# A change to a kernel

A Trainium2 kernel in raw Bass. Each change is traced through the code before it is run; then its result is given, and at the end why.

## The inputs

From the reference program:

~~~python
kernel_name = 'mk_seq_preln_d1_jaxref_r4_8f208d'
~~~

The reference program's inputs, by name, type and shape:

~~~text
L0_attn_x: float32 [2, 2048, 256]
L0_attn_W: float32 [256, 1024]
L0_attn_b: float32 [1024]
L0_attn_input_bias: float32 [256]
L0_attn_scale: float32 [256]
L0_ffn_ln_gamma: float32 [256]
L0_ffn_ln_beta: float32 [256]
L0_ffn_fc1_q: int32 [256, 1024]
L0_ffn_fc1_scales: float32 [2, 1024]
L0_ffn_fc1_bias: float32 [1024]
L0_ffn_fc2_q: int32 [1024, 256]
L0_ffn_fc2_scales: float32 [8, 256]
L0_ffn_fc2_bias: float32 [256]
~~~

## The kernel

This version passes the check below. Parts that the changes do not touch are left out, as marked.

~~~python
from contextlib import ExitStack
import concourse.bass as bass
from concourse import mybir
F32 = mybir.dt.float32
F32R = mybir.dt.float32r
I32 = mybir.dt.int32
ALU = mybir.AluOpType
ACT = mybir.ActivationFunctionType
P = 128
SEQS, STEPS, D = 2, 2048, 256
GATES, F = 4 * D, 1024
T = 512
TT = T // P
CHUNKS = SEQS * STEPS // T
KD = D // P
KF = F // P
GJ = GATES // P
CAP = 10.0
EPS_N, EPS_RMS, EPS_LN = 1e-6, 1e-8, 1e-5
ZERO_POINT = 128.0
GATE_ORDER = [0, 1, 2, 3, 6, 7, 4, 5]
Z_SOONER = [0, 1, 4, 5, 2, 3, 6, 7]
I_TILES, F_TILES, Z_TILES, O_TILES = (0, 1), (2, 3), (4, 5), (6, 7)
COL_B, COL_IB, COL_GAMMA, COL_BETA, COL_B1 = 0, GJ, GJ + KD, GJ + 2 * KD, GJ + 3 * KD
COLS = COL_B1 + KF
XBUFS = 5
YBUFS = 4
TINY = 2.0 ** -60
IDLE_PASSES = 16
def at(c, per, k):
    return per * c + k
def tile_of(c, j):
    return Z_SOONER[j] if c == 3 else j
def exists(c):
    return 0 <= c < CHUNKS
def layer(nc, x, w_gates, cols, scale_row, fc1_q, fc1_scale_cols, fc2_q, fc2_scales, b2_row, out):
    x_view = x.rearrange("s (c t p) d -> s c p t d", t=TT, p=P)
    out_view = out.rearrange("s (c t p) d -> s c p t d", t=TT, p=P)
    with ExitStack() as ctx:
        def sb(name, shape, dt=F32):
            return ctx.enter_context(nc.sbuf_tensor(name, shape, dt))
        def ps(name, shape):
            return ctx.enter_context(nc.psum_tensor(name, shape, F32))
        def sem(name):
            return ctx.enter_context(nc.semaphore(name))
        wg_hi = sb("wg_hi", [P, KD, GATES], F32R)
        wg_lo = sb("wg_lo", [P, KD, GATES], F32R)
# ... lines 48 to 51 left out
        wg_raw = sb("wg_raw", [P, KD, GATES])
# ... lines 53 to 69 left out
        rows = sb("rows", [P, XBUFS, TT, D])
        xn = sb("xn", [P, TT, D])
# ... lines 72 to 84 left out
        bn1 = sb("bn1", [P, TT, 6])
        mv1 = sb("mv1", [P, TT, 2])
        ve1 = sb("ve1", [P, 2, TT])
        nm1 = sb("nm1", [P, 2, TT])
        r1 = sb("r1", [P, 2, TT])
        nr1 = sb("nr1", [P, 2, TT])
# ... lines 91 to 100 left out
        minus_half = sb("minus_half", [P, TT])
# ... lines 102 to 104 left out
        def z_bank(u):
            return z_ps[:, u].rearrange("p n d -> p (n d)")
        def gate_bank(c, j):
            if c == 1 and j in Z_TILES:
                return z_bank(j - Z_TILES[0])
            if c == 3 and j < 4:
                return mm_ps[:, 2 + j % 2]
            return mm_ps[:, (j + 2) % 4 if c == 2 or (c == 1 and j in O_TILES) else j % 4]
        def fc1_bank(c, j):
            if c == 0 and j in (4, 5):
                return z_bank(j - 4)
            return mm_ps[:, j % 4 if c > 0 else j % 6]
        def fc2_out(c, n):
            if c == CHUNKS - 1 and n == TT - 1:
                return mm_ps[:, 0, 0:D]
            return z_ps[:, n // 2, n % 2]
        def xt(c):
            if c == 1:
                return [y_hi[:, 0:KD], y_lo[:, 0:KD]]
            return [y_more[:, 0:KD], y_more[:, KD:2 * KD]] if c == 3 else [xt_hi[:], xt_lo[:]]
        def y_high_of(c, j):
            if c != CHUNKS - 2:
                return y_hi[:, j]
            return (wg_hi if j < 4 else wg_lo)[:, j % 4 // 2, j % 2 * T:j % 2 * T + T]
        def y_low_of(c, j):
            if c != CHUNKS - 2:
                return y_lo[:, j]
            if j < 4:
                return (xt_hi if j < 2 else xt_lo)[:, j % 2]
            return y_more[:, j - 4]
        ident_ready, half_ready, zeros_ready = sem("ident_ready"), sem("half_ready"), sem("zeros_ready")
        wg_in = [sem(f"wg_in{k}") for k in range(KD)]
        q1_in, q2_in, s1_in, s2_in, col_in, row_in, b2_in = (sem(n) for n in (
            "q1_in", "q2_in", "s1_in", "s2_in", "col_in", "row_in", "b2_in"))
        bias_ready, b2_halved, carry_zeroed = sem("bias_ready"), sem("b2_halved"), sem("carry_zeroed")
        wg_split_hi, wg_split_lo = sem("wg_split_hi"), sem("wg_split_lo")
        w1_scaled, w1_rounded, w1_ready = sem("w1_scaled"), sem("w1_rounded"), sem("w1_ready")
        unit_step, ratio_step, share_ready = sem("unit_step"), sem("ratio_step"), sem("share_ready")
        ratio_spread, share_spread = sem("ratio_spread"), sem("share_spread")
        w2_scaled, w2_rounded, w2_ready = (sem(n) for n in ("w2_scaled", "w2_rounded", "w2_ready"))
        w1_negated = sem("w1_negated")
        beta_w1, b1_ready = sem("beta_w1"), sem("b1_ready")
        x_half_landed = sem("x_half_landed")
        x_landed = [sem(f"x_landed{b}") for b in range(XBUFS)]
        out_landed = [sem(f"out_landed{u}") for u in range(2)]
        ln1_stat, ln1_r, xn_done = sem("ln1_stat"), sem("ln1_r"), sem("xn_done")
        xt_ready, xt_hi_done, xt_lo_done = sem("xt_ready"), sem("xt_hi_done"), sem("xt_lo_done")
        pre_done, gate_done = sem("pre_done"), sem("gate_done")
        i_ready, iz_ready = sem("i_ready"), sem("iz_ready")
        max_done, den_done, num_done, carried = (sem(n) for n in ("max_done", "den_done", "num_done", "carried"))
        denom_ready, recip_done = sem("denom_ready"), sem("recip_done")
        oc_ready = sem("oc_ready")
        newton_done, h_done, ht_ready = sem("newton_done"), sem("h_done"), sem("ht_ready")
        sq_done, ms_ready, rrms_ready = sem("sq_done"), sem("ms_ready"), sem("rrms_ready")
        hs_done, x1_done = sem("hs_done"), sem("x1_done")
        ln2_stat, ln2_r, g_done = sem("ln2_stat"), sem("ln2_r"), sem("g_done")
        base_r, base_done = sem("base_r"), sem("base_done")
        biased = [sem(f"biased{u}") for u in range(2)]
        gt_ready, gt_hi_done, gt_lo_done = sem("gt_ready"), sem("gt_hi_done"), sem("gt_lo_done")
        fc1_done, silu_done = sem("fc1_done"), sem("silu_done")
        y_hi_done, y_lo_done = sem("y_hi_done"), sem("y_lo_done")
        fc2_done, final_done = sem("fc2_done"), sem("final_done")
        block = ctx.enter_context(nc.Block())
        @block.sync
        def _(sp):
            def load_x(c):
                if c >= XBUFS:
                    for u in range(2):
                        sp.wait_ge(out_landed[u], at(c - XBUFS, 16, 16))
                sp.dma_start(rows[:, c % XBUFS], x_view[c % SEQS, c // SEQS]).then_inc(x_landed[c % XBUFS], 16)
            sp.dma_start(rows[:, 0, 0:2], x_view[0, 0, :, 0:2]).then_inc(x_half_landed, 16)
            sp.dma_start(wg_raw[:, 0], w_gates[0:P, :]).then_inc(wg_in[0], 16)
            sp.dma_start(col[:], cols).then_inc(col_in, 16)
            load_x(1)
            load_x(2)
            sp.dma_start(q1[:], fc1_q.rearrange("(k p) f -> p k f", p=P)).then_inc(q1_in, 16)
            sp.dma_start(scale_bc[:], scale_row.partition_broadcast(P)).then_inc(row_in, 16)
            sp.dma_start(q2[:], fc2_q.rearrange("(k p) f -> p k f", p=P)).then_inc(q2_in, 16)
            sp.wait_ge(wg_split_lo, KD)
            sp.dma_start(s2, fc2_scales.partition_broadcast(P)).then_inc(s2_in, 16)
            sp.dma_start(b2_bc[:], b2_row.partition_broadcast(P)).then_inc(b2_in, 16)
            load_x(3)
            load_x(4)
            for c in range(CHUNKS):
                for u in range(2 if c < CHUNKS - 1 else 1):
                    sp.wait_ge(final_done, at(c, 2, u + 1))
                    sp.dma_start(out_view[c % SEQS, c // SEQS, :, 2 * u:2 * u + 2],
                                 rows[:, c % XBUFS, 2 * u:2 * u + 2]).then_inc(out_landed[u], 16)
                if exists(c + XBUFS):
                    load_x(c + XBUFS)
            c = CHUNKS - 1
            for n in range(2, TT):
                sp.wait_ge(final_done, at(c, 2, n))
                sp.dma_start(out_view[c % SEQS, c // SEQS, :, n], rows[:, c % XBUFS, n]).then_inc(out_landed[1], 16)
            sp.wait_ge(out_landed[0], 16 * CHUNKS)
            sp.wait_ge(out_landed[1], 16 * (CHUNKS + 1))
        @block.tensor
        def _(pe):
            def three_passes(dst, w_pair, w_at, a_pair, a_at, start, stop):
                (wh, wl), (ah, al) = w_pair, a_pair
                pe.matmul(dst, wh[w_at], ah[a_at], start=start, stop=False)
                pe.matmul(dst, wh[w_at], al[a_at], start=False, stop=False)
                return pe.matmul(dst, wl[w_at], ah[a_at], start=False, stop=stop)
            def gates(c, tiles):
                x_hi, x_lo = xt(c)
                for j in tiles:
                    if c == 1 and j in Z_TILES:
                        pe.wait_ge(w1_scaled, 1)
                    elif c == 1 and j in O_TILES:
                        pe.wait_ge(gate_done, at(1, 8, j - 5))
                    elif c == 3 and j < 2:
                        pe.wait_ge(gate_done, at(2, 8, j + 5))
                    elif c == 3 and j < 4:
                        pe.wait_ge(silu_done, at(0, 8, j + 1))
                    elif c == 3 and j < 6:
                        pe.wait_ge(silu_done, at(0, 8, j + 3))
                    elif j >= 4:
                        pe.wait_ge(gate_done, at(c, 8, j - 3))
                    elif c >= 3:
                        pe.wait_ge(silu_done, at(c - 3, 8, j + 5))
                    elif c == 2 and j < 2:
                        pe.wait_ge(gate_done, at(1, 8, j + 3))
                    elif c >= 1:
                        pe.wait_ge(gate_done, at(c - 1, 8, j + 5))
                    dst = gate_bank(c, j)
                    f = slice(GATE_ORDER[tile_of(c, j)] * P, GATE_ORDER[tile_of(c, j)] * P + P)
                    if j > 0:
                        for k in range(KD):
                            ins = three_passes(dst, (wg_hi, wg_lo), (slice(None), k, f), (x_hi, x_lo),
                                               (slice(None), k), k == 0, k == KD - 1)
                        ins.then_inc(pre_done, 1)
                        continue
                    for k in range(KD):
                        pe.wait_ge(xt_hi_done, at(c, 2, k + 1))
                        pe.matmul(dst, wg_hi[:, k, f], x_hi[:, k], start=(k == 0), stop=False)
                        pe.matmul(dst, wg_lo[:, k, f], x_hi[:, k], start=False, stop=False)
                    for k in range(KD):
                        pe.wait_ge(xt_lo_done, at(c, 2, k + 1))
                        ins = pe.matmul(dst, wg_hi[:, k, f], x_lo[:, k], start=False, stop=(k == KD - 1))
                    ins.then_inc(pre_done, 1)
            def first_two_gates():
                x_hi, x_lo = xt(0)
                f = [slice(GATE_ORDER[j] * P, GATE_ORDER[j] * P + P) for j in range(2)]
                for k in range(KD):
                    pe.wait_ge(xt_hi_done, k + 1)
                    pe.wait_ge(wg_split_hi, k + 1)
                    for j in range(2):
                        pe.matmul(gate_bank(0, j), wg_hi[:, k, f[j]], x_hi[:, k], start=(k == 0), stop=False)
                    pe.wait_ge(wg_split_lo, k + 1)
                    for j in range(2):
                        pe.matmul(gate_bank(0, j), wg_lo[:, k, f[j]], x_hi[:, k], start=False, stop=False)
# ... lines 256 to 293 left out
            def fc2_block(c, n, k):
                dst, rows_of = fc2_out(c, n), slice(n * P, n * P + P)
                hi, lo = y_high_of(c, k)[:, rows_of], y_low_of(c, k)[:, rows_of]
                pe.matmul(dst, hi, w2_hi[:, k], start=(k == 0), stop=False)
                pe.matmul(dst, hi, w2_lo[:, k], start=False, stop=False)
                return pe.matmul(dst, lo, w2_hi[:, k], start=False, stop=(k == KF - 1))
            def fc2(c, tiles, blocks=range(KF)):
                for n in tiles:
                    u = n // 2
                    if n % 2 == 0:
                        pe.wait_ge(final_done, at(c - 1, 2, u + 1))
                    for k in blocks:
                        if n == 0:
                            pe.wait_ge(y_lo_done, at(c, 8, k + 1))
                        ins = fc2_block(c, n, k)
                    if blocks[-1] == KF - 1 and (n % 2 or (c == CHUNKS - 1 and n == 2)):
                        ins.then_inc(fc2_done, 1)
# ... lines 311 to 323 left out
            def fc2_both(c):
                for k in range(KF):
                    for u in range(2):
                        if k == 0:
                            pe.wait_ge(final_done, at(c - 1, 2, u + 1))
                        if u == 0:
                            pe.wait_ge(y_lo_done, at(c, 8, k + 1))
                        fc2_block(c, 2 * u, k)
            def x_turned(c):
                pe.wait_ge(xn_done, at(c, 4, 4))
                for k in range(KD):
                    if c in (1, 2):
                        pe.wait_ge(xt_lo_done, at(c - 1, 2, k + 1))
                    elif c == 3:
                        pe.wait_ge(hs_done, at(0, 4, 2 * k + 2))
                    elif c > 3:
                        pe.wait_ge(gt_lo_done, at(c - 3, 2, k + 1))
                    for n in range(TT):
                        ins = pe.transpose(t_ps[:, k, n * P:(n + 1) * P], xn[:, n, k * P:(k + 1) * P], ident[:])
                    ins.then_inc(xt_ready, 1)
            def g_turned(c):
                pe.wait_ge(g_done, at(c, 4, 4))
                for k in range(KD):
                    if c == 0:
                        pe.wait_ge(xt_lo_done, at(3, 2, k + 1))
                    else:
                        pe.wait_ge(hs_done, at(c, 4, 2 * k + 2))
                    for n in range(TT):
                        ins = pe.transpose(t_ps[:, k, n * P:(n + 1) * P], g[:, n, k * P:(k + 1) * P], ident[:])
                    ins.then_inc(gt_ready, 1)
# ... lines 354 to 366 left out
            def shifted_bias(tiles):
                pe.wait_ge(w1_scaled, KD)
                for j in tiles:
                    for k in range(KD):
                        f = slice(j * P, (j + 1) * P)
                        ins = pe.matmul(z_ps[:, 1, 0, j:j + 1], w1_f[:, f] if k else w1_hi[:, 0, f].bitcast(F32),
                                        col[:, COL_BETA + k:COL_BETA + k + 1], start=(k == 0), stop=(k == KD - 1))
                if tiles[-1] == KF - 1:
                    ins.then_inc(beta_w1, 1)
            def idle_passes(count):
                for _ in range(count):
                    pe.matmul(mm_ps[:, 3], gt_hi[:, 0, 0:P], gt_hi[:, 0], start=True, stop=True)
            def spread(of):
                for j in range(KF):
                    ins = pe.transpose(z_bank(j // 4)[:, j % 4 * P:j % 4 * P + P], of[:, j:j + 1].to_broadcast([P, P]),
                                       ident[:])
                return ins
# ... lines 384 to 386 left out
            for n in range(TT):
                pe.wait_ge(xn_done, n + 1)
                for k in range(KD):
                    ins = pe.transpose(t_ps[:, k, n * P:(n + 1) * P], xn[:, n, k * P:(k + 1) * P], ident[:])
                    if n == TT - 1:
                        ins.then_inc(xt_ready, 1)
            first_two_gates()
            gates(0, range(2, 6))
# ... lines 395 to 461 left out
        def _(act):
            def capped(c):
                return xn[:].rearrange("p t d -> p (t d)").rearrange("p (k m) -> p k m", m=T) if c == 3 else rec[c % 2][:, 1]
            def gates(c, tiles):
                s = c % 2
                for j in tiles:
                    if c >= 2 and j == (2 if c == 3 else 0):
                        act.wait_ge(h_done, at(c - 2, 1, 1))
                    act.wait_ge(pre_done, at(c, 8, j + 1))
                    m = tile_of(c, j)
                    bias, tile = gate_bias[:, m:m + 1], gate_bank(c, j)
                    if m in I_TILES:
                        ins = act.activation(capped(c)[:, m], tile, ACT.Tanh, bias=bias, scale=1.0 / CAP)
                    elif m in F_TILES:
                        ins = act.activation(f_gate[:, s, m - 2], tile, ACT.Sigmoid, bias=bias, scale=-1.0)
                    elif m in Z_TILES:
                        ins = act.activation(rec[s][:, 2, m - 4], tile, ACT.Tanh, bias=bias)
                    else:
                        ins = act.activation(o_gate[:, s, m - 6], tile, ACT.Sigmoid, bias=bias)
                    ins.then_inc(gate_done, 1)
            def exp_i(c):
                act.wait_ge(gate_done, at(c, 8, 2))
                act.activation(rec[c % 2][:, 1], capped(c), ACT.Exp, scale=CAP).then_inc(i_ready, 1)
            def reciprocal(c):
                r = rec[c % 2][:, 1]
                act.wait_ge(denom_ready, at(c, 1, 1))
                act.activation(r, rec[c % 2][:, 0], ACT.Ln).then_inc(recip_done, 1)
                act.wait_ge(recip_done, at(c, 2, 1))
                act.activation(r, r, ACT.Exp, scale=-1.0).then_inc(recip_done, 1)
            def x_normalised(c, tiles=range(TT)):
                act.wait_ge(ln1_r, at(c, 2, 2))
                act.wait_ge(xt_ready, at(c - 1, 2, 2))
                if c == 4:
                    act.wait_ge(i_ready, at(3, 1, 1))
                for n in tiles:
                    act.activation(xn[:, n], rows[:, c % XBUFS, n], ACT.Identity, bias=nr1[:, c % 2, n:n + 1],
                                   scale=r1[:, c % 2, n:n + 1]).then_inc(xn_done, 1)
            def x_high(c):
                if c == 2:
                    act.wait_ge(pre_done, at(0, 8, 8))
                elif c == 4:
                    act.wait_ge(pre_done, at(2, 8, 8))
                elif c >= 5:
                    act.wait_ge(pre_done, at(c - 1, 8, 8))
                for k in range(KD):
                    act.wait_ge(xt_ready, at(c, 2, k + 1))
                    act.activation(xt(c)[0][:, k], t_ps[:, k], ACT.Copy).then_inc(xt_hi_done, 1)
            def g_high(c):
                for k in range(KD):
                    act.wait_ge(gt_ready, at(c, 2, k + 1))
                    act.activation(gt_hi[:, k], t_ps[:, k], ACT.Copy,
                                   scale=col[:, COL_GAMMA + k:COL_GAMMA + k + 1]).then_inc(gt_hi_done, 1)
            def square_sums(c):
                for n in range(TT):
                    if n % 2 == 0:
                        act.wait_ge(ht_ready, at(c, 2, n // 2 + 1))
                    act.activation(g[:, n], t_ps[:, n // 2, n % 2 * D:n % 2 * D + D], ACT.Square,
                                   accum_out=sumsq[:, c % 2, n:n + 1]).then_inc(sq_done, 1)
            def g_normalised(c):
                act.wait_ge(ln2_r, at(c, 2, 2))
                for n in range(TT):
                    act.activation(g[:, n], rows[:, c % XBUFS, n], ACT.Identity, bias=nr2[:, 1, n:n + 1],
                                   scale=r2[:, 1, n:n + 1]).then_inc(g_done, 1)
            def silu_alone(c, tiles):
                for j in tiles:
                    act.wait_ge(fc1_done, at(c, 8, j + 1))
                    if c >= 1 or j >= YBUFS:
                        act.wait_ge(y_lo_done, at(c, 8, j + 1 - YBUFS))
                    act.activation(y[:, j % YBUFS], fc1_bank(c, j), ACT.Silu, bias=b1_all[:, j:j + 1],
                                   scale=unit[:, j:j + 1]).then_inc(silu_done, 1)
            def silu(c, tiles):
                for j in tiles:
                    act.wait_ge(fc1_done, at(c, 8, j + 1))
                    if c >= 1 or j >= YBUFS:
                        act.wait_ge(y_lo_done, at(c, 8, j + 1 - YBUFS))
                    act.activation(y[:, j % YBUFS], fc1_bank(c, j), ACT.Silu, bias=b1_all[:, j:j + 1],
                                   scale=unit[:, j:j + 1]).then_inc(silu_done, 1)
                    act.wait_ge(silu_done, at(c, 8, j + 1))
                    act.activation(y_high_of(c, j), y[:, j % YBUFS], ACT.Copy).then_inc(y_hi_done, 1)
            act.dma_start(rows[:, 0, 2:TT], x_view[0, 0, :, 2:TT]).then_inc(x_landed[0], 16)
            act.dma_start(wg_raw[:, 1], w_gates[P:2 * P, :]).then_inc(wg_in[1], 16)
            act.preload_act_table_set("sigmoid_and_others")
            for k in range(KD):
                act.wait_ge(wg_in[k], 16)
                act.activation(wg_hi[:, k], wg_raw[:, k], ACT.Copy).then_inc(wg_split_hi, 1)
            x_high(0)
            act.wait_ge(bias_ready, 3)
            gates(0, I_TILES)
            act.preload_act_table_set("natural_log_exp_and_others")
            exp_i(0)
            act.preload_act_table_set("sigmoid_and_others")
            gates(0, F_TILES)
            gates(0, range(4, 6))
            x_high(1)
            gates(0, range(6, GJ))
            x_normalised(2)
            gates(1, I_TILES)
            act.preload_act_table_set("natural_log_exp_and_others")
# ... lines 560 to 566 left out
            act.wait_ge(w1_scaled, 1)
            act.activation(w1_hi[:, 1], w1_f, ACT.Copy).then_inc(w1_rounded, 1)
            x_normalised(3)
            gates(2, range(2, 5))
            x_high(3)
# ... lines 572 to 576 left out
            for u in range(2):
                half = slice(u * KF // 2, (u + 1) * KF // 2)
                act.activation(w2_hi[:, half], w2_f[:, half], ACT.Copy).then_inc(w2_rounded, 1)
            act.preload_act_table_set("natural_log_exp_and_others")
            exp_i(2)
# ... lines 582 to 585 left out
            for j in range(2):
                act.wait_ge(silu_done, at(0, 8, j + 1))
                act.activation(y_hi[:, j], y[:, j], ACT.Copy).then_inc(y_hi_done, 1)
            silu(0, range(2, 4))
            silu_alone(0, range(4, KF))
            square_sums(1)
            gates(3, range(2, 4))
            for j in range(4, KF):
                act.wait_ge(silu_done, at(0, 8, j + 1))
                act.activation(y_hi[:, j], y[:, j % YBUFS], ACT.Copy).then_inc(y_hi_done, 1)
            act.preload_act_table_set("sigmoid_and_others")
            gates(3, range(4, GJ))
# ... lines 598 to 644 left out
            reciprocal(7)
            act.preload_act_table_set("silu_and_others")
            silu(6, range(0, 2))
            square_sums(7)
            silu(6, range(2, KF))
            g_normalised(7)
            g_high(7)
            silu(7, range(KF))
        @block.vector
        def _(dve):
            def ln1_sums(c):
                b = c % XBUFS
                if c == 0:
                    dve.wait_ge(x_half_landed, 16)
                else:
                    dve.wait_ge(x_landed[b], at(c // XBUFS, 16, 16))
                for n in range(TT):
                    if c == 0 and n == 2:
                        dve.wait_ge(x_landed[0], 16)
                    dve.bn_stats(bn1[:, n], rows[:, b, n]).then_inc(ln1_stat, 1)
            def ln1_means(c):
                s = c % 2
                dve.wait_ge(ln1_stat, at(c, 10, TT))
                for n in range(TT):
                    dve.bn_aggr(mv1[:, n], bn1[:, n]).then_inc(ln1_stat, 1)
                dve.wait_ge(ln1_stat, at(c, 10, 2 * TT))
                if c >= 2:
                    dve.wait_ge(ln1_r, at(c - 2, 2, 2))
                dve.tensor_scalar(ve1[:, s], mv1[:, :, 1], EPS_LN, None, ALU.add).then_inc(ln1_stat, 1)
                dve.tensor_scalar(nm1[:, s], mv1[:, :, 0], -1.0, None, ALU.mult).then_inc(ln1_stat, 1)
            def ln1(c):
                ln1_sums(c)
                ln1_means(c)
            def x_normalised(c):
                dve.wait_ge(ln1_r, at(c, 2, 2))
                if c >= 1:
                    dve.wait_ge(xt_ready, at(c - 1, 2, 2))
                for n in range(TT):
                    dve.tensor_scalar(xn[:, n], rows[:, c % XBUFS, n], r1[:, c % 2, n:n + 1], nr1[:, c % 2, n:n + 1],
                                      ALU.mult, ALU.add).then_inc(xn_done, 1)
            def x_low(c):
                for k in range(KD):
                    dve.wait_ge(xt_hi_done, at(c, 2, k + 1))
                    dve.tensor_tensor(xt(c)[1][:, k], t_ps[:, k], xt(c)[0][:, k].bitcast(F32), ALU.subtract
                                      ).then_inc(xt_lo_done, 1)
            def g_low(c):
                for k in range(KD):
                    dve.wait_ge(gt_hi_done, at(c, 2, k + 1))
                    dve.scalar_tensor_tensor(out=gt_lo[:, k], in0=t_ps[:, k],
                                             scalar=col[:, COL_GAMMA + k:COL_GAMMA + k + 1],
                                             in1=gt_hi[:, k].bitcast(F32), op0=ALU.mult, op1=ALU.subtract
                                             ).then_inc(gt_lo_done, 1)
            def maximum(c, blocks):
                s = c % 2
                dve.wait_ge(i_ready, at(c, 1, 1))
                dve.wait_ge(gate_done, at(c, 8, 6 if c == 3 else 4))
                if c >= 2:
                    dve.wait_ge(ht_ready, at(c - 2, 2, 2))
                    dve.wait_ge(carried, at(c - 2, 2, 2))
                else:
                    dve.wait_ge(carry_zeroed, 2)
                for k in blocks:
                    dve.tensor_tensor_scan(rec[s][:, 0, k], f_gate[:, s, k], rec[s][:, 1, k], carry[:, s, 0, k:k + 1],
                                           ALU.mult, ALU.max).then_inc(max_done, 1)
            def denominators(c, blocks):
                s = c % 2
                dve.wait_ge(iz_ready, at(c, 1, 1))
                for k in blocks:
                    dve.tensor_tensor_scan(rec[s][:, 1, k], f_gate[:, s, k], rec[s][:, 1, k], carry[:, s, 1, k:k + 1],
                                           ALU.mult, ALU.add).then_inc(den_done, 1)
            def divisor(c):
                s = c % 2
                dve.wait_ge(max_done, at(c, 2, 2))
                dve.wait_ge(den_done, at(c, 2, 2))
                dve.tensor_copy(carry[:, s, 0:2], rec[s][:, 0:2, :, T - 1]).then_inc(carried, 1)
                dve.wait_ge(carried, at(c, 2, 1))
                dve.scalar_tensor_tensor(out=rec[s][:, 0], in0=rec[s][:, 0], scalar=EPS_N, in1=rec[s][:, 1],
                                         op0=ALU.mult, op1=ALU.add).then_inc(denom_ready, 1)
            def numerators(c, blocks=range(KD)):
                s = c % 2
                for k in blocks:
                    dve.tensor_tensor_scan(rec[s][:, 2, k], f_gate[:, s, k], rec[s][:, 2, k], carry[:, s, 2, k:k + 1],
                                           ALU.mult, ALU.add).then_inc(num_done, 1)
                if blocks[-1] < KD - 1:
                    return
                dve.wait_ge(num_done, at(c, 2, 2))
                dve.tensor_copy(carry[:, s, 2], rec[s][:, 2, :, T - 1]).then_inc(carried, 1)
            def input_times_z(c):
                r = rec[c % 2]
                dve.wait_ge(i_ready, at(c, 1, 1))
                dve.wait_ge(gate_done, at(c, 8, 6))
                dve.tensor_tensor(r[:, 2], r[:, 2], r[:, 1], ALU.mult).then_inc(iz_ready, 1)
            def o_times_c(c):
                oc = rec[c % 2][:, 2]
                dve.wait_ge(carried, at(c, 2, 2))
                dve.wait_ge(gate_done, at(c, 8, 8))
                dve.tensor_tensor(oc, oc, o_gate[:, c % 2], ALU.mult).then_inc(oc_ready, 1)
            def newton(c):
                d = rec[c % 2][:, 0]
                dve.wait_ge(recip_done, at(c, 2, 2))
                dve.tensor_tensor(d, d, rec[c % 2][:, 1], ALU.mult).then_inc(newton_done, 1)
            def refined(c):
                v = rec[c % 2][:, 1]
                dve.wait_ge(newton_done, at(c, 2, 1))
                dve.scalar_tensor_tensor(out=v, in0=rec[c % 2][:, 0], scalar=2.0, in1=v, op0=ALU.subtract,
                                         op1=ALU.mult, reverse0=True).then_inc(newton_done, 1)
            def h(c):
                dve.wait_ge(newton_done, at(c, 2, 2))
                dve.wait_ge(oc_ready, at(c, 1, 1))
                dve.tensor_tensor(rec[c % 2][:, 0], rec[c % 2][:, 1], rec[c % 2][:, 2], ALU.mult).then_inc(h_done, 1)
            def mean_square(c):
                dve.wait_ge(sq_done, at(c, 4, 4))
                dve.tensor_scalar(meansq[:, c % 2], sumsq[:, c % 2], 1.0 / D, EPS_RMS, ALU.mult, ALU.add
                                  ).then_inc(ms_ready, 1)
            def h_scaled(c):
                dve.wait_ge(rrms_ready, at(c, 1, 1))
                for n in range(TT):
                    dve.scalar_tensor_tensor(out=g[:, n], in0=t_ps[:, n // 2, n % 2 * D:n % 2 * D + D],
                                             scalar=rrms[:, c % 2, n:n + 1], in1=scale_bc[:],
                                             op0=ALU.mult, op1=ALU.mult).then_inc(hs_done, 1)
            def residual(c):
                b = c % XBUFS
                dve.wait_ge(hs_done, at(c, 4, 4))
                dve.wait_ge(xn_done, at(c, 4, 4))
                dve.tensor_tensor(rows[:, b], rows[:, b], g[:], ALU.add).then_inc(x1_done, 1)
            def ln2_sums(c):
                dve.wait_ge(x1_done, at(c, 1, 1))
                for n in range(TT):
                    dve.bn_stats(bn2[:, n], rows[:, c % XBUFS, n]).then_inc(ln2_stat, 1)
            def ln2(c):
                s = c % 2
                dve.wait_ge(ln2_stat, at(c, 11, TT))
                for n in range(TT):
                    dve.bn_aggr(mv2[:, n], bn2[:, n]).then_inc(ln2_stat, 1)
                dve.wait_ge(ln2_stat, at(c, 11, 2 * TT))
                if c >= 2:
                    dve.wait_ge(base_r, at(c - 2, 3, 3))
                dve.tensor_scalar(ve2[:, s, 1], mv2[:, :, 1], 1.0 + EPS_LN, EPS_LN * EPS_LN, ALU.mult, ALU.add
                                  ).then_inc(ln2_stat, 1)
                dve.tensor_scalar(nm2[:, s], mv2[:, :, 0], -1.0, None, ALU.mult).then_inc(ln2_stat, 1)
                dve.tensor_scalar(ve2[:, s, 0], mv2[:, :, 1], EPS_LN, None, ALU.add).then_inc(ln2_stat, 1)
            def y_low(c, tiles):
                for j in tiles:
                    dve.wait_ge(y_hi_done, at(c, 8, j + 1))
                    dve.tensor_tensor(y_low_of(c, j), y[:, j % YBUFS], y_high_of(c, j).bitcast(F32), ALU.subtract
                                      ).then_inc(y_lo_done, 1)
            def last_final(n):
                b = (CHUNKS - 1) % XBUFS
                dve.wait_ge(fc2_done, at(CHUNKS - 1, 2, n))
                dve.wait_ge(biased[(CHUNKS - 1) % 2], 16 * (CHUNKS // 2))
                dve.scalar_tensor_tensor(out=rows[:, b, n], in0=fc2_out(CHUNKS - 1, n), scalar=0.5, in1=rows[:, b, n],
                                         op0=ALU.mult, op1=ALU.add).then_inc(final_done, 1)
            def final(c, u):
                b = c % XBUFS
                dve.wait_ge(fc2_done, at(c, 2, u + 1))
                dve.wait_ge(biased[c % 2], at(c // 2, 16, 16))
                dve.scalar_tensor_tensor(out=rows[:, b, 2 * u:2 * u + 2], in0=z_ps[:, u], scalar=0.5,
                                         in1=rows[:, b, 2 * u:2 * u + 2], op0=ALU.mult, op1=ALU.add
                                         ).then_inc(final_done, 1)
            dve.memset(gt_hi[:, 0].bitcast(F32), 0.0).then_inc(zeros_ready, 1)
            dve.memset(minus_half[:], -0.5).then_inc(half_ready, 1)
            dve.memset(carry[:, :, 0], 1.0).then_inc(carry_zeroed, 1)
            dve.memset(carry[:, :, 1:3], 0.0).then_inc(carry_zeroed, 1)
            ln1(0)
            x_normalised(0)
            for k in range(KD):
                dve.wait_ge(wg_split_hi, k + 1)
                dve.tensor_tensor(wg_lo[:, k], wg_raw[:, k], wg_hi[:, k].bitcast(F32), ALU.subtract
                                  ).then_inc(wg_split_lo, 1)
            x_low(0)
            dve.wait_ge(col_in, 16)
            dve.scalar_tensor_tensor(out=gate_bias[:, 0:2], in0=col[:, 0:2], scalar=1.0,
                                     in1=col[:, COL_IB:COL_IB + KD], op0=ALU.mult, op1=ALU.add).then_inc(bias_ready, 1)
            dve.tensor_scalar(gate_bias[:, 2:4], col[:, 2:4], -1.0, None, ALU.mult)
            dve.tensor_copy(gate_bias[:, 4:6], col[:, 6:8])
            dve.tensor_copy(gate_bias[:, 6:8], col[:, 4:6]).then_inc(bias_ready, 1)
            dve.wait_ge(bias_ready, 2)
            dve.tensor_scalar(gate_bias[:, 0:2], gate_bias[:, 0:2], 1.0 / CAP, None, ALU.mult).then_inc(bias_ready, 1)
            ln1(1)
            ln1_sums(2)
            x_normalised(1)
            dve.wait_ge(s1_in, 16)
            dve.tensor_tensor(tiny[:], s1[:, 0], s1[:, 0], ALU.mult).then_inc(unit_step, 1)
            dve.wait_ge(unit_step, 1)
            dve.tensor_scalar(tiny[:], tiny[:], TINY * TINY, 2.0 * TINY, ALU.is_lt, ALU.mult).then_inc(unit_step, 1)
            dve.wait_ge(unit_step, 2)
            dve.tensor_tensor(unit[:], s1[:, 0], tiny[:], ALU.add).then_inc(unit_step, 1)
            dve.wait_ge(unit_step, 3)
            dve.reciprocal(per_unit[:], unit[:]).then_inc(ratio_step, 1)
# ... lines 834 to 836 left out
            dve.wait_ge(unit_step, 4)
            dve.tensor_scalar(share[:], share[:], -1.0, 1.0, ALU.mult, ALU.add).then_inc(share_ready, 1)
            ln1_means(2)
            maximum(0, range(KD))
# ... lines 841 to 843 left out
            dve.scalar_tensor_tensor(out=w1_f, in0=q1[:, 1], scalar=-ZERO_POINT,
                                     in1=z_ps[:].rearrange("p u n d -> p (u n d)"),
                                     op0=ALU.add, op1=ALU.mult).then_inc(w1_scaled, 1)
            denominators(0, range(KD))
            divisor(0)
# ... lines 849 to 857 left out
            dve.scalar_tensor_tensor(out=w1_hi[:, 0], in0=q1[:, 0], scalar=-ZERO_POINT,
                                     in1=z_ps[:].rearrange("p u n d -> p (u n d)"),
                                     op0=ALU.add, op1=ALU.mult).then_inc(w1_scaled, 1)
            dve.wait_ge(row_in, 16)
            h_scaled(0)
# ... lines 863 to 868 left out
            dve.scalar_tensor_tensor(out=w2_f, in0=q2[:], scalar=-ZERO_POINT, in1=s2,
                                     op0=ALU.add, op1=ALU.mult).then_inc(w2_scaled, 1)
            maximum(1, range(KD))
            g_low(0)
# ... lines 873 to 876 left out
            dve.wait_ge(b1_ready, 1)
            dve.tensor_tensor(b1_all[:], b1_all[:], col[:, COL_B1:COL_B1 + KF], ALU.add).then_inc(b1_ready, 1)
            numerators(1)
            o_times_c(1)
            newton(1)
            refined(1)
            h(1)
            y_low(0, range(0, 4))
            dve.wait_ge(w2_rounded, 2)
            dve.tensor_tensor(w2_lo[:], w2_f, w2_hi[:].bitcast(F32), ALU.subtract).then_inc(w2_ready, 1)
            mean_square(1)
            ln1_sums(4)
            h_scaled(1)
            y_low(0, range(4, KF))
            residual(1)
            ln2_sums(1)
# ... lines 893 to 895 left out
            denominators(2, range(KD))
            divisor(2)
            numerators(2, range(0, 1))
            g_low(1)
            numerators(2, range(1, KD))
            newton(2)
            o_times_c(2)
            refined(2)
            y_low(1, range(0, 1))
            h(2)
            y_low(1, range(1, 2))
            x_low(4)
            y_low(1, range(2, 4))
            mean_square(2)
            final(0, 0)
            h_scaled(2)
            y_low(1, range(4, 5))
            residual(2)
            y_low(1, range(5, 6))
            final(0, 1)
            ln2_sums(2)
            y_low(1, range(6, 7))
            ln2(2)
            y_low(1, range(7, KF))
            maximum(3, range(KD))
            for t in range(4, CHUNKS - 1):
                if t == 4:
                    ln1(t + 1)
                    denominators(t - 1, range(KD))
                    divisor(t - 1)
                    numerators(t - 1)
                    o_times_c(t - 1)
                    g_low(t - 2)
                    newton(t - 1)
                    refined(t - 1)
                    h(t - 1)
                    x_low(t + 1)
                    y_low(t - 2, range(0, 1))
                    input_times_z(t)
                    y_low(t - 2, range(1, 2))
                    final(t - 3, 0)
                else:
                    y_low(t - 3, range(6, KF))
                    ln1(t + 1)
                    if t == 5:
                        maximum(t - 1, range(KD))
# ... lines 942 to 997 left out
            h(7)
            y_low(6, range(0, 2))
            mean_square(7)
            h_scaled(7)
            final(5, 1)
            residual(7)
            y_low(6, range(2, 5))
            ln2_sums(7)
            ln2(7)
            y_low(6, range(5, KF))
            g_low(7)
            final(6, 0)
            y_low(7, range(KF))
            final(6, 1)
            final(7, 0)
            last_final(2)
            last_final(3)
        @block.gpsimd
        def _(pool):
            def negated(lo, hi, done):
                pool.tensor_scalar(lo, hi.bitcast(F32), -1.0, 0.0, ALU.mult, ALU.add).then_inc(done, 1)
            def whole_added(lo, whole, done, ready):
                pool.wait_ge(done, 1)
                pool.dma_start(lo, whole, accum_op=ALU.add).then_inc(ready, 16)
            def ln1_root(c):
                s = c % 2
                pool.wait_ge(ln1_stat, at(c, 10, 10))
                if c >= 2:
                    pool.wait_ge(xn_done, at(c - 2, 4, 4))
                pool.tensor_tensor(r1[:, s], ve1[:, s], minus_half[:], ALU.pow).then_inc(ln1_r, 1)
                pool.wait_ge(ln1_r, at(c, 2, 1))
                pool.tensor_tensor(nr1[:, s], nm1[:, s], r1[:, s], ALU.mult).then_inc(ln1_r, 1)
            def input_times_z(c):
                r = rec[c % 2]
                pool.wait_ge(i_ready, at(c, 1, 1))
                pool.wait_ge(gate_done, at(c, 8, 6))
                pool.tensor_tensor(r[:, 2], r[:, 2], r[:, 1], ALU.mult).then_inc(iz_ready, 1)
            def rms_root(c):
                pool.wait_ge(ms_ready, at(c, 1, 1))
                pool.tensor_tensor(rrms[:, c % 2], meansq[:, c % 2], minus_half[:], ALU.pow).then_inc(rrms_ready, 1)
            def ln2_root(c):
                s = c % 2
                pool.wait_ge(ln2_stat, at(c, 11, 11))
                if c >= 1:
                    pool.wait_ge(g_done, at(c - 1, 4, 4))
                pool.tensor_tensor(r2[:, 1], ve2[:, s, 1], minus_half[:], ALU.pow).then_inc(ln2_r, 1)
                pool.wait_ge(ln2_r, at(c, 2, 1))
                pool.tensor_tensor(nr2[:, 1], nm2[:, s], r2[:, 1], ALU.mult).then_inc(ln2_r, 1)
            def g_normalised(c):
                pool.wait_ge(ln2_r, at(c, 2, 2))
                for n in range(TT):
                    pool.tensor_scalar(g[:, n], rows[:, c % XBUFS, n], r2[:, 1, n:n + 1], nr2[:, 1, n:n + 1],
                                       ALU.mult, ALU.add).then_inc(g_done, 1)
            def base(c):
                s, b = c % 2, c % XBUFS
                pool.wait_ge(ln2_stat, at(c, 11, 11))
                if c >= 1:
                    pool.wait_ge(base_done, at(c - 1, 4, 4))
                pool.tensor_tensor(r2[:, 0], ve2[:, s, 0], minus_half[:], ALU.pow).then_inc(base_r, 1)
                pool.wait_ge(base_r, at(c, 3, 1))
                pool.tensor_tensor(nr2[:, 0], nm2[:, s], r2[:, 0], ALU.mult).then_inc(base_r, 1)
                pool.tensor_scalar(up2[:], r2[:, 0], 1.0, None, ALU.add).then_inc(base_r, 1)
                pool.wait_ge(base_r, at(c, 3, 3))
                pool.wait_ge(g_done, at(c, 4, 4))
                for n in range(TT):
                    pool.tensor_scalar(rows[:, b, n], rows[:, b, n], up2[:, n:n + 1], nr2[:, 0, n:n + 1],
                                       ALU.mult, ALU.add).then_inc(base_done, 1)
                pool.wait_ge(base_done, at(c, 4, 4))
                pool.wait_ge(b2_halved, 1)
                pool.dma_start(rows[:, b], b2_bc[:].unsqueeze(1).to_broadcast([P, TT, D]), accum_op=ALU.add
                               ).then_inc(biased[c % 2], 16)
            pool.dma_start(s1[:], fc1_scale_cols).then_inc(s1_in, 16)
            pool.memset(ident[:], 0.0).then_inc(ident_ready, 1)
            pool.wait_ge(ident_ready, 1)
            pool.affine_select(out=ident[:], in_=ident[:], compare_op=ALU.not_equal, fill=1.0, base=0,
                               pattern=[[-1, P]], channel_multiplier=1).then_inc(ident_ready, 1)
            pool.wait_ge(half_ready, 1)
            ln1_root(0)
            ln1_root(1)
            ln1_root(2)
            input_times_z(0)
            pool.wait_ge(b2_in, 16)
            pool.tensor_scalar(b2_bc[:], b2_bc[:], 0.5, 0.0, ALU.mult, ALU.add).then_inc(b2_halved, 1)
            ln1_root(3)
            rms_root(0)
            pool.wait_ge(w1_rounded, 1)
            negated(w1_lo[:], w1_hi[:, 1], w1_negated)
            whole_added(w1_lo[:], w1_f, w1_negated, w1_ready)
            pool.wait_ge(x1_done, at(0, 1, 1))
            input_times_z(1)
# ... lines 1088 to 1090 left out
            ln2_root(1)
            ln1_root(4)
            base(0)
            pool.wait_ge(h_done, at(2, 1, 1))
# ... lines 1095 to 1098 left out
            for t in range(4, CHUNKS - 1):
                ln1_root(t + 1)
                base(t - 3)
                rms_root(t - 1)
# ... lines 1103 to 1112 left out
def kernel(L0_attn_x, L0_attn_W, L0_attn_b, L0_attn_input_bias, L0_attn_scale, L0_ffn_ln_gamma, L0_ffn_ln_beta,
# ... lines 1114 to 1117 left out
    def by_partition(v):
        return np.asarray(v).reshape(-1, P).T
# ... lines 1120 to 1133 left out
    args = [nc.dram_tensor(n, a.shape, mybir.dt.from_np(a.dtype), kind="ExternalInput").ap() for n, a in arrays.items()]
    out = nc.dram_tensor("out", (SEQS, STEPS, D), F32, kind="ExternalOutput").ap()
# ... lines 1136 to 1139 left out
~~~

## The check

Each version is built for the chip and then run in the instruction-level simulator with its race detector on. The run must end, and the outputs must be finite and agree with the reference within bounds. A version can fail by a data race, a semaphore race, a deadlock, NaN or inf, wrong values, a read of memory that it has not written, or a refusal by the build. The simulator fills memory that was never written with NaN and refuses most reads of bytes that still belong to an earlier tile.

## Change 1, to the kernel above

~~~diff
--- before.py
+++ after.py
@@ -133,7 +133,7 @@
                 return (xt_hi if j < 2 else xt_lo)[:, j % 2]
             return y_more[:, j - 4]
         ident_ready, half_ready, zeros_ready = sem("ident_ready"), sem("half_ready"), sem("zeros_ready")
-        wg_in = [sem(f"wg_in{k}") for k in range(KD)]
+        wg_in = [[sem(f"wg_in{u}{k}") for k in range(KD)] for u in range(2)]
         q1_in, q2_in, s1_in, s2_in, col_in, row_in, b2_in = (sem(n) for n in (
             "q1_in", "q2_in", "s1_in", "s2_in", "col_in", "row_in", "b2_in"))
         bias_ready, b2_halved, carry_zeroed = sem("bias_ready"), sem("b2_halved"), sem("carry_zeroed")
@@ -147,6 +147,7 @@
         x_half_landed = sem("x_half_landed")
         x_landed = [sem(f"x_landed{b}") for b in range(XBUFS)]
         out_landed = [sem(f"out_landed{u}") for u in range(2)]
+        first_stat, first_r = sem("first_stat"), sem("first_r")
         ln1_stat, ln1_r, xn_done = sem("ln1_stat"), sem("ln1_r"), sem("xn_done")
         xt_ready, xt_hi_done, xt_lo_done = sem("xt_ready"), sem("xt_hi_done"), sem("xt_lo_done")
         pre_done, gate_done = sem("pre_done"), sem("gate_done")
@@ -173,14 +174,15 @@
                         sp.wait_ge(out_landed[u], at(c - XBUFS, 16, 16))
                 sp.dma_start(rows[:, c % XBUFS], x_view[c % SEQS, c // SEQS]).then_inc(x_landed[c % XBUFS], 16)
             sp.dma_start(rows[:, 0, 0:2], x_view[0, 0, :, 0:2]).then_inc(x_half_landed, 16)
-            sp.dma_start(wg_raw[:, 0], w_gates[0:P, :]).then_inc(wg_in[0], 16)
+            for u in range(2):
+                sp.dma_start(wg_raw[:, 0, u * T:(u + 1) * T], w_gates[0:P, u * T:(u + 1) * T]).then_inc(wg_in[u][0], 16)
             sp.dma_start(col[:], cols).then_inc(col_in, 16)
             load_x(1)
             load_x(2)
             sp.dma_start(q1[:], fc1_q.rearrange("(k p) f -> p k f", p=P)).then_inc(q1_in, 16)
             sp.dma_start(scale_bc[:], scale_row.partition_broadcast(P)).then_inc(row_in, 16)
             sp.dma_start(q2[:], fc2_q.rearrange("(k p) f -> p k f", p=P)).then_inc(q2_in, 16)
-            sp.wait_ge(wg_split_lo, KD)
+            sp.wait_ge(wg_split_lo, 2 * KD)
             sp.dma_start(s2, fc2_scales.partition_broadcast(P)).then_inc(s2_in, 16)
             sp.dma_start(b2_bc[:], b2_row.partition_broadcast(P)).then_inc(b2_in, 16)
             load_x(3)
@@ -208,6 +210,8 @@
             def gates(c, tiles):
                 x_hi, x_lo = xt(c)
                 for j in tiles:
+                    if c == 0 and j == 4:
+                        pe.wait_ge(wg_split_lo, 2 * KD)
                     if c == 1 and j in Z_TILES:
                         pe.wait_ge(w1_scaled, 1)
                     elif c == 1 and j in O_TILES:
@@ -539,11 +543,15 @@
                     act.wait_ge(silu_done, at(c, 8, j + 1))
                     act.activation(y_high_of(c, j), y[:, j % YBUFS], ACT.Copy).then_inc(y_hi_done, 1)
             act.dma_start(rows[:, 0, 2:TT], x_view[0, 0, :, 2:TT]).then_inc(x_landed[0], 16)
-            act.dma_start(wg_raw[:, 1], w_gates[P:2 * P, :]).then_inc(wg_in[1], 16)
+            for u in range(2):
+                act.dma_start(wg_raw[:, 1, u * T:(u + 1) * T], w_gates[P:2 * P, u * T:(u + 1) * T]
+                              ).then_inc(wg_in[u][1], 16)
             act.preload_act_table_set("sigmoid_and_others")
-            for k in range(KD):
-                act.wait_ge(wg_in[k], 16)
-                act.activation(wg_hi[:, k], wg_raw[:, k], ACT.Copy).then_inc(wg_split_hi, 1)
+            for u in range(2):
+                for k in range(KD):
+                    act.wait_ge(wg_in[u][k], 16)
+                    act.activation(wg_hi[:, k, u * T:(u + 1) * T], wg_raw[:, k, u * T:(u + 1) * T], ACT.Copy
+                                   ).then_inc(wg_split_hi, 1)
             x_high(0)
             act.wait_ge(bias_ready, 3)
             gates(0, I_TILES)
@@ -654,13 +662,8 @@
         def _(dve):
             def ln1_sums(c):
                 b = c % XBUFS
-                if c == 0:
-                    dve.wait_ge(x_half_landed, 16)
-                else:
-                    dve.wait_ge(x_landed[b], at(c // XBUFS, 16, 16))
+                dve.wait_ge(x_landed[b], at(c // XBUFS, 16, 16))
                 for n in range(TT):
-                    if c == 0 and n == 2:
-                        dve.wait_ge(x_landed[0], 16)
                     dve.bn_stats(bn1[:, n], rows[:, b, n]).then_inc(ln1_stat, 1)
             def ln1_means(c):
                 s = c % 2
@@ -672,13 +675,44 @@
                     dve.wait_ge(ln1_r, at(c - 2, 2, 2))
                 dve.tensor_scalar(ve1[:, s], mv1[:, :, 1], EPS_LN, None, ALU.add).then_inc(ln1_stat, 1)
                 dve.tensor_scalar(nm1[:, s], mv1[:, :, 0], -1.0, None, ALU.mult).then_inc(ln1_stat, 1)
+            def first_ln1():
+                dve.wait_ge(x_half_landed, 16)
+                for n in range(2):
+                    dve.bn_stats(bn1[:, n], rows[:, 0, n]).then_inc(first_stat, 1)
+                dve.wait_ge(first_stat, 2)
+                for n in range(2):
+                    dve.bn_aggr(mv1[:, n], bn1[:, n]).then_inc(first_stat, 1)
+                dve.wait_ge(first_stat, 4)
+                dve.tensor_scalar(ve1[:, 0, 0:2], mv1[:, 0:2, 1], EPS_LN, None, ALU.add).then_inc(first_stat, 1)
+                dve.tensor_scalar(nm1[:, 0, 0:2], mv1[:, 0:2, 0], -1.0, None, ALU.mult).then_inc(first_stat, 1)
+                dve.wait_ge(x_landed[0], 16)
+                for n in range(2, TT):
+                    dve.bn_stats(bn1[:, n], rows[:, 0, n]).then_inc(ln1_stat, 2)
+                dve.wait_ge(ln1_stat, 4)
+                for n in range(2, TT):
+                    dve.bn_aggr(mv1[:, n], bn1[:, n]).then_inc(ln1_stat, 2)
+                dve.wait_ge(ln1_stat, 8)
+                dve.tensor_scalar(ve1[:, 0, 2:TT], mv1[:, 2:TT, 1], EPS_LN, None, ALU.add).then_inc(ln1_stat, 1)
+                dve.tensor_scalar(nm1[:, 0, 2:TT], mv1[:, 2:TT, 0], -1.0, None, ALU.mult).then_inc(ln1_stat, 1)
+            def first_x_normalised(u):
+                if u == 0:
+                    dve.wait_ge(first_r, 2)
+                else:
+                    dve.wait_ge(ln1_r, 2)
+                for n in range(2 * u, 2 * u + 2):
+                    dve.tensor_scalar(xn[:, n], rows[:, 0, n], r1[:, 0, n:n + 1], nr1[:, 0, n:n + 1],
+                                      ALU.mult, ALU.add).then_inc(xn_done, 1)
+            def wg_low(u, k):
+                half = slice(u * T, (u + 1) * T)
+                dve.wait_ge(wg_split_hi, u * KD + k + 1)
+                dve.tensor_tensor(wg_lo[:, k, half], wg_raw[:, k, half], wg_hi[:, k, half].bitcast(F32), ALU.subtract
+                                  ).then_inc(wg_split_lo, 1)
             def ln1(c):
                 ln1_sums(c)
                 ln1_means(c)
             def x_normalised(c):
                 dve.wait_ge(ln1_r, at(c, 2, 2))
-                if c >= 1:
-                    dve.wait_ge(xt_ready, at(c - 1, 2, 2))
+                dve.wait_ge(xt_ready, at(c - 1, 2, 2))
                 for n in range(TT):
                     dve.tensor_scalar(xn[:, n], rows[:, c % XBUFS, n], r1[:, c % 2, n:n + 1], nr1[:, c % 2, n:n + 1],
                                       ALU.mult, ALU.add).then_inc(xn_done, 1)
@@ -805,13 +839,14 @@
             dve.memset(minus_half[:], -0.5).then_inc(half_ready, 1)
             dve.memset(carry[:, :, 0], 1.0).then_inc(carry_zeroed, 1)
             dve.memset(carry[:, :, 1:3], 0.0).then_inc(carry_zeroed, 1)
-            ln1(0)
-            x_normalised(0)
+            first_ln1()
+            first_x_normalised(0)
+            wg_low(0, 0)
+            first_x_normalised(1)
+            wg_low(0, 1)
+            x_low(0)
             for k in range(KD):
-                dve.wait_ge(wg_split_hi, k + 1)
-                dve.tensor_tensor(wg_lo[:, k], wg_raw[:, k], wg_hi[:, k].bitcast(F32), ALU.subtract
-                                  ).then_inc(wg_split_lo, 1)
-            x_low(0)
+                wg_low(1, k)
             dve.wait_ge(col_in, 16)
             dve.scalar_tensor_tensor(out=gate_bias[:, 0:2], in0=col[:, 0:2], scalar=1.0,
                                      in1=col[:, COL_IB:COL_IB + KD], op0=ALU.mult, op1=ALU.add).then_inc(bias_ready, 1)
@@ -905,18 +940,15 @@
             h(2)
             y_low(1, range(1, 2))
             x_low(4)
-            y_low(1, range(2, 4))
+            y_low(1, range(2, 6))
+            final(0, 0)
+            final(0, 1)
+            y_low(1, range(6, KF))
             mean_square(2)
-            final(0, 0)
             h_scaled(2)
-            y_low(1, range(4, 5))
             residual(2)
-            y_low(1, range(5, 6))
-            final(0, 1)
             ln2_sums(2)
-            y_low(1, range(6, 7))
             ln2(2)
-            y_low(1, range(7, KF))
             maximum(3, range(KD))
             for t in range(4, CHUNKS - 1):
                 if t == 4:
@@ -1019,6 +1051,15 @@
             def whole_added(lo, whole, done, ready):
                 pool.wait_ge(done, 1)
                 pool.dma_start(lo, whole, accum_op=ALU.add).then_inc(ready, 16)
+            def first_ln1_root():
+                halves = slice(0, 2), slice(2, TT)
+                for u, stat, count, r in ((0, first_stat, 6, first_r), (1, ln1_stat, 10, ln1_r)):
+                    pool.wait_ge(stat, count)
+                    pool.tensor_tensor(r1[:, 0, halves[u]], ve1[:, 0, halves[u]], minus_half[:, halves[u]], ALU.pow
+                                       ).then_inc(r, 1)
+                    pool.wait_ge(r, 1)
+                    pool.tensor_tensor(nr1[:, 0, halves[u]], nm1[:, 0, halves[u]], r1[:, 0, halves[u]], ALU.mult
+                                       ).then_inc(r, 1)
             def ln1_root(c):
                 s = c % 2
                 pool.wait_ge(ln1_stat, at(c, 10, 10))
@@ -1072,7 +1113,7 @@
             pool.affine_select(out=ident[:], in_=ident[:], compare_op=ALU.not_equal, fill=1.0, base=0,
                                pattern=[[-1, P]], channel_multiplier=1).then_inc(ident_ready, 1)
             pool.wait_ge(half_ready, 1)
-            ln1_root(0)
+            first_ln1_root()
             ln1_root(1)
             ln1_root(2)
             input_times_z(0)
~~~

### Trace

1. Hunks in order.
- `wg_in` becomes a 2 by 2 list of semaphores; `first_stat` and `first_r` are added.
- SP loads `wg_raw[:, 0]` as two 512-column halves; the wait before the `s2` load becomes `2 * KD`.
- PE `gates` gets a wait on `wg_split_lo` at c=0, j=4.
- ACT loads `wg_raw[:, 1]` in halves and rounds `wg_hi` in four pieces.
- DVE `ln1_sums` loses its c=0 case; `first_ln1`, `first_x_normalised` and `wg_low` are added; `x_normalised` always waits on `xt_ready`.
- The DVE start is reordered around these.
- DVE chunk-2 stretch: `y_low(1, ...)`, `final(0, 0/1)` and `mean_square(2)`...`ln2(2)` change places.
- Pool gets `first_ln1_root` in place of `ln1_root(0)`.

2. Weight loads. With T=512 and GATES=1024, u=0 covers columns 0..511 and u=1 covers 512..1023, so nothing is missed or doubled. Each of the four DMAs has its own semaphore (`wg_in00`..`wg_in11`), so two DMAs in flight never share a count; the Trainium skill's DMA page warns against sharing. ACT waits `wg_in[u][k]` for 16 before reading that exact half. Four more semaphores net against the 256 on the core, of which some are reserved: the named list stays below that.

3. Rounding order on ACT: (u0,k0), (u0,k1), (u1,k0), (u1,k1), so `wg_split_hi` reads 1, 2, 3, 4. `wg_low(u, k)` waits `u * KD + k + 1`: 1, 2, 3, 4. They match. DVE issues `wg_low(0,0)`, `(0,1)`, `(1,0)`, `(1,1)`, so `wg_split_lo` rises in the same order.

4. Can PE read a half not yet split? `first_two_gates` waits `wg_split_hi` and `wg_split_lo` for k+1, meaning u=0 at k. Its columns are `GATE_ORDER[0..1]*P`, 0..255: inside u=0. Then j=2, 3 use columns 256..511, still u=0, both k covered by the earlier waits. j=4 uses GATE_ORDER 6, columns 768..895, in u=1. The new `pe.wait_ge(wg_split_lo, 2 * KD)` waits for 4, and each `wg_low` followed its `wg_split_hi`, so `wg_hi` is covered too. j=5, 6, 7 follow on the same queue. The rest of `first_two_gates` is left out; its printed waits are enough for the weights.

5. The `s2` DMA follows `wg_split_lo` 4. If `s2` lies over `wg_raw` (its declaration is left out), all four DVE reads are complete, and the ACT reads precede them through `wg_split_hi`. Closed by that wait.

6. `first_ln1` counts. `first_stat`: 2 sums, wait 2; 2 aggregates, wait 4; two scalars, total 6. Pool waits 6. `ln1_stat`: 2 x 2 = 4, wait 4; 2 x 2 = 8, wait 8; +1 +1 = 10. Pool waits 10, and chunk 1 starts from 10 with `at(1, 10, 4)` = 14. The count is whole, and every increment comes from in-order DVE.

7. Is an increment of 2 on a DVE instruction legal? The Trainium skill's overview says compute semaphores go by 1, beside DMA by 16; it does not say that a builder refuses 2. The passing code printed uses only 1 on engines. This stays an unclosed risk, not a demonstrated refusal.

8. `first_ln1` data. `x_half_landed` covers rows 0:2 of slot 0; `x_landed[0]` at 16 covers 2:TT. `ve1[:, 0, 0:2]` and `mv1[:, 0:2, 1]` are both [P, 2]. Every slice of `bn1` and `mv1` is written before it is read, with a wait between. Removing the c=0 case from `ln1_sums` harms nothing if it is no longer called with 0; the printed calls start at 1.

9. `first_ln1_root`: u=0 waits `first_stat` 6, writes `r1[:, 0, 0:2]`, waits `first_r` 1, writes `nr1`, reaching 2. u=1 does the same with `ln1_stat` 10 and `ln1_r`, reaching 2. `half_ready` was waited for first, so `minus_half` is written. DVE waits `first_r` 2 for tiles 0, 1 and `ln1_r` 2 for tiles 2, 3. Slices [P, 2] are consistent; each Pool core reads back its own partitions, with a wait.

10. Reuse of slot 0 at chunk 2: DVE `ln1_means(2)` waits `ln1_r` 2, covering the second half; the first half was covered for DVE by its earlier wait on `first_r` 2. Pool `ln1_root(2)` waits `xn_done` 4, which is two plus two increments of `first_x_normalised`. PE waits `xn_done` n+1 for n=0..3 and gets them in tile order.

11. Startup cycle? DVE `x_low(0)` waits ACT `x_high(0)`, which waits PE `xt_ready`, which waits `xn_done` 4, already issued before on DVE. ACT's four roundings wait only on DMAs. `wg_low(1, k)` follows `x_low(0)`; PE needs it only at j=4, and needs `x_low(0)` for j=0, 1. No edge returns. `bias_ready` 3 comes after `wg_low(1,1)`, which itself waits only for ACT roundings issued earlier, and after the `col_in` wait, a DMA's. Closed.

12. `x_normalised(c)` on DVE with `at(c - 1, 2, 2)`: the printed call is c=1, giving 2. Equal to the old branch.

13. The chunk-2 reorder: same set? y_low tiles: 0, 1, then 2..5, then 6, 7: all eight in order, so `y_lo_done` keeps its meaning. `final(0,0)` and `final(0,1)` remain in order. `mean_square`, `h_scaled`, `residual`, `ln2_sums`, `ln2` keep their order with their own waits.

14. Can the reorder hang? Now tiles 4..7, `final(0,0)` and `final(0,1)` precede `mean_square(2)`. `silu(1, j)` needs `y_lo_done(1, j-3)`: for j=7 that is 4 tiles, issued earlier on DVE. `final(0, u)` needs `fc2_done` and `biased[0]`. Pool `base(0)` stands before `wait_ge(h_done, at(2, 1, 1))`, behind `ln2_root(1)` and `ln1_root(4)`; `x_low(4)` on DVE already implies the latter's results. `fc2(0)` needs `y_lo_done(0)` 8, long done. A cycle would need PE or ACT to place `g_turned(2)` or work behind it before `silu(1, 7)` or `fc2(0, 2..3)`. Those stretches are left out. The printed tail has `silu(6, range(2, KF))` before `g_normalised(7)`, which is suggestive but not proof for chunk 1. Open, with no failure shown.

15. Data in that stretch: `final(0, u)` writes rows slot 0; `residual(2)` touches slot 2. `z_ps[:, u]` reads keep their `fc2_done` waits. `h_scaled(2)` reads `t_ps` later than before; later writers wait on `hs_done`, as in `g_turned`. Nothing new is exposed.

16. Weighing. No race, unwritten read or wrong count appears. The riskiest new access is PE reading the second weight half at j=4, closed by `pe.wait_ge(wg_split_lo, 2 * KD)`. The remaining doubts are a hang through unprinted ACT or PE order, then a refusal of the increment of 2. The forecast is a pass.

Verdict before the run: it passes the check (chance of passing: 84 in 100).

### Result

The version passed the check.

## Why change 1 passed

A near version failed with a semaphore race:

~~~text
SemaphoreRace: Activation (I-2192) waits for semaphore $103 wg_in0 >= 16, which can be met by SP (I-53) (incremented it to 16) and also by SP (I-54) (incremented it to 32): on hardware the wait may pass after either.
~~~

From that version to this one:

~~~diff
--- before.py
+++ after.py
@@ -134,5 +134,5 @@
             return y_more[:, j - 4]
         ident_ready, half_ready, zeros_ready = sem("ident_ready"), sem("half_ready"), sem("zeros_ready")
-        wg_in = [sem(f"wg_in{k}") for k in range(KD)]
+        wg_in = [[sem(f"wg_in{u}{k}") for k in range(KD)] for u in range(2)]
         q1_in, q2_in, s1_in, s2_in, col_in, row_in, b2_in = (sem(n) for n in (
             "q1_in", "q2_in", "s1_in", "s2_in", "col_in", "row_in", "b2_in"))
@@ -176,5 +176,5 @@
             sp.dma_start(rows[:, 0, 0:2], x_view[0, 0, :, 0:2]).then_inc(x_half_landed, 16)
             for u in range(2):
-                sp.dma_start(wg_raw[:, 0, u * T:(u + 1) * T], w_gates[0:P, u * T:(u + 1) * T]).then_inc(wg_in[0], 16)
+                sp.dma_start(wg_raw[:, 0, u * T:(u + 1) * T], w_gates[0:P, u * T:(u + 1) * T]).then_inc(wg_in[u][0], 16)
             sp.dma_start(col[:], cols).then_inc(col_in, 16)
             load_x(1)
@@ -546,9 +546,9 @@
             for u in range(2):
                 act.dma_start(wg_raw[:, 1, u * T:(u + 1) * T], w_gates[P:2 * P, u * T:(u + 1) * T]
-                              ).then_inc(wg_in[1], 16)
+                              ).then_inc(wg_in[u][1], 16)
             act.preload_act_table_set("sigmoid_and_others")
             for u in range(2):
                 for k in range(KD):
-                    act.wait_ge(wg_in[k], 16 * (u + 1))
+                    act.wait_ge(wg_in[u][k], 16)
                     act.activation(wg_hi[:, k, u * T:(u + 1) * T], wg_raw[:, k, u * T:(u + 1) * T], ACT.Copy
                                    ).then_inc(wg_split_hi, 1)
@@ -941,16 +941,13 @@
             y_low(1, range(1, 2))
             x_low(4)
-            y_low(1, range(2, 4))
+            y_low(1, range(2, 6))
+            final(0, 0)
+            final(0, 1)
+            y_low(1, range(6, KF))
             mean_square(2)
-            final(0, 0)
             h_scaled(2)
-            y_low(1, range(4, 5))
             residual(2)
-            y_low(1, range(5, 6))
-            final(0, 1)
             ln2_sums(2)
-            y_low(1, range(6, 7))
             ln2(2)
-            y_low(1, range(7, KF))
             maximum(3, range(KD))
             for t in range(4, CHUNKS - 1):
~~~

The easiest place to break was the splitting of each weight load. Two DMAs for one `k` are in flight together, with no wait between them on the issuing queue. The passing version declares `wg_in = [[sem(f"wg_in{u}{k}") for k in range(KD)] for u in range(2)]`, increments `wg_in[u][0]` or `wg_in[u][1]`, and waits `act.wait_ge(wg_in[u][k], 16)`. Each semaphore has one DMA, so 16 can only mean that this half has landed.

The near version put both halves on `wg_in[0]` and waited `16 * (u + 1)`. Its message names that wait: `wg_in0 >= 16` can be met by SP I-53 or by SP I-54. The wait of 16 does not identify the first half; the later wait of 32 needs both increments. The shared `wg_in[1]` on the ACT side likely had the same fault, but the message does not name it.

The deciding rule comes from the message, and the Trainium skill's DMA page supports it: two in-flight DMAs on one semaphore can fill each other's count. The DVE reorder between the two versions has no part in this message.

Downstream, `wg_split_hi` is matched by `u * KD + k + 1`, and PE's wait for `2 * KD`, which is 4, guards the second half before j=4. The chip was not run.

The trace in hindsight. The forecast was right. Step 2 decided it: one semaphore per half, tied to the skill's warning about shared counts. Its final ranking instead chose PE's read at j=4 as the riskiest access; step 4 closes that soundly, but the near run shows the load semaphores to be the tighter spot.



Step 7 left open whether an engine increment of 2 would be refused; the build and simulator accepted it, which settles nothing about the chip. Step 14 left open a hang through unprinted ACT and PE order; the run ended, so none occurred in the simulator. Step 5 and the remainder of `first_two_gates` in step 4 rested partly on left-out lines, and step 4 said which printed waits sufficed.

To carry over. When one DMA is split into pieces that are in flight together and consumed separately, check that each piece has its own completion semaphore; a first wait of 16 on a shared one cannot tell which piece landed.
